# A change to a kernel

A Trainium2 kernel in raw Bass for eight cores. Each change is traced through the code before it is run; then its result is given, and at the end why.

## The inputs

The reference program's inputs, by name, type and shape, before any split over the cores:

~~~text
x: float32 [16, 56, 56, 384]
L0_conv_w_h: float32 [384, 384]
L0_conv_b_h: float32 [384]
L0_conv_w_c: float32 [384, 384]
L0_conv_b_c: float32 [384]
L0_conv_w_r1: float32 [384, 96]
L0_conv_b_r1: float32 [96]
L0_conv_w_r2: float32 [96, 1152]
L0_conv_b_r2: float32 [1152]
L0_conv_w_p: float32 [384, 384]
L0_conv_b_p: float32 [384]
~~~

## The kernel

This version passes the check below. Parts that the changes do not touch are left out, as marked.

~~~python
import numpy as np
import concourse.bass as bass
from concourse import mybir
from contextlib import ExitStack
WINDOW_W, WINDOW_C = 5, 20
LOW, HIGH = WINDOW_C // 2, WINDOW_C - WINDOW_C // 2 - 1
SHIFT_PERIOD = 8
SHIFTS = (-2, -1, 0, 1, 2, 1, 0, -1)
MOVED = tuple(r for r in range(SHIFT_PERIOD) if SHIFTS[r])
STILL = tuple(r for r in range(SHIFT_PERIOD) if not SHIFTS[r])
GROUPS = 32
EPS = 1e-5
TINY = 2.0 ** -63
P = 128
CORES = 8
ERF_TOP = (-2.72614225801306e-10, 2.77068142495902e-08, -2.10102402082508e-06, -5.69250639462346e-05,
           -7.34990630326855e-04, -2.95459980854025e-03, -1.60960333262415e-02)
ERF_LOW = (0.0, 0.0, -1.45660718464996e-05, -2.13374055278905e-04, -1.68282697438203e-03,
           -7.37332916720468e-03, -1.42647390514189e-02)
def geometry(shape):
    B, H, W, C = shape
    g = dict(B=B, H=H, W=W, C=C, KT=C // P, NPX=H * W, ROWS=8)
    g["PITCH"] = W + 2
    g["CHUNKS"] = H // g["ROWS"]
    g["CPX"] = g["ROWS"] * W
    return g
def edge_rows(C):
    KT, rows, at = C // P, [], 0
    for k in range(KT - 1):
        rows.append((k, P - LOW, LOW, at))
        at += LOW
    for k in range(1, KT):
        rows.append((k, 0, HIGH, at))
        at += HIGH
    return rows, at
def channel_slabs(C):
    KT, each = C // P, P // SHIFT_PERIOD
    def block(t, r):
        return [t * P + q * SHIFT_PERIOD + r for q in range(each)]
    last = [block(KT - 1, r) for r in MOVED]
    more = SHIFT_PERIOD - len(MOVED)
    slabs = [sum([block(t, r) for r in MOVED] + last[more * t:more * (t + 1)], []) for t in range(KT - 1)]
    rest = sum(last[more * (KT - 1):], [])
    return slabs, rest, [c for c in range(C) if c % SHIFT_PERIOD in STILL]
def constant_blob(g):
    C, KT, W, H = g["C"], g["KT"], g["W"], g["H"]
    blobs, at = ([], []), {}
    def put(name, a, blob=0):
        full = np.zeros((P, a.shape[1]), np.float32)
        full[:a.shape[0]] = a
        n = sum(b.shape[1] for b in blobs[blob])
        blobs[blob].append(full)
        at[name] = (n, n + a.shape[1])
# ... lines 54 to 61 left out
    for m, members in enumerate(slabs + [3 * rest]):
        for k in range(KT):
            near = same[k * P:(k + 1) * P][:, members]
            if near.any():
                put(f"slab{k}{m}", np.pad(near, ((0, 0), (0, P - len(members)))), 1)
    box = ((c[:, None] >= c[None, :] - LOW) & (c[:, None] <= c[None, :] + HIGH)).astype(np.float64)
    rows, _ = edge_rows(C)
    for m in range(KT):
        edge = np.zeros((P, P))
        for k, first, count, row in rows:
            if abs(k - m) == 1:
                part = box[k * P + first:k * P + first + count, m * P:(m + 1) * P]
                edge[row:row + count] = part
# ... lines 75 to 92 left out
    def __init__(self, eng, sem, per_image, image):
        self.eng, self.sem, self.per, self.base, self.k = eng, sem, per_image, per_image * image, 0
    def __call__(self, ins):
        self.k += 1
        ins.then_inc(self.sem, 1)
    def settle(self):
        self.eng.wait_ge(self.sem, self.base + self.k)
    def then(self, ins):
        self(ins)
        self.settle()
    def end(self):
        assert self.k == self.per, (self.k, self.per)
def build(nc, g, at, xP, whT, whsT, wcT, w_p, w_r1, w_r2, vecs, blob, ones, outP):
    f32, f16, bf16 = mybir.dt.float32, mybir.dt.float16, mybir.dt.bfloat16
    ALU, ACT, AX = mybir.AluOpType, mybir.ActivationFunctionType, mybir.AxisListType
    B, H, W, C, KT, NPX = (g[k] for k in ("B", "H", "W", "C", "KT", "NPX"))
    ROWS, CHUNKS, CPX, PITCH = (g[k] for k in ("ROWS", "CHUNKS", "CPX", "PITCH"))
    assert B == 2
    CQ = w_r1.shape[1]
    BANK = 512
    HALO = 2 * W
    SLAB = ROWS * PITCH
    LEAD = WINDOW_W
    ROW = LEAD + SLAB
    WS = 64.0
    GM = KT * CHUNKS
    NF = 2 * KT
    SLOT = (0, 1, 2, 0, 1, 2, 1)
    SLOTS = 3
    USES = [SLOT.count(s) for s in range(SLOTS)]
    slabs, rest, still = channel_slabs(C)
    FULL, REST = len(slabs), len(rest)
    REST_K = 3 * REST
    NH = FULL * P + REST_K
    EACH = P // SHIFT_PERIOD
    STILL_AT, STILL_STEP = STILL[0], STILL[1] - STILL[0]
    XG0, XG1, XH, XA = 14, 15, 12, 10
    READS = ((0, 1, 2, 3, 4, 5, 6), (6, 5, 4, 0, 1, 2, 3))
    STAGED = (4, 5, 6)
    EDGES, EDGE_N = edge_rows(C)
    LOWROW = P // 2
    EDGE_K = LOWROW + EDGE_N
    x_v = xP.rearrange("b n p (t q) -> b n p t q", t=KT)
    out_v = outP.rearrange("b n p (t q) -> b n p t q", t=KT)
    ctx = ExitStack()
    with ctx:
        def sb(name, shape, dt=f32):
            return ctx.enter_context(nc.sbuf_tensor(name, shape, dt))
        def sem(name):
            return ctx.enter_context(nc.semaphore(name))
        cst = sb("cst", [P, blob.shape[1]])
        one16 = sb("one16", [P, 2 * ones.shape[1]], bf16)
        parts = dict(wh=KT * (NH + len(still)), wcc=2 * KT * C, wp16=KT * C, wr2=KT * P * 3, r_h=KT * CQ, r_c=KT * CQ)
        arena = sb("arena", [P, sum(parts.values())])
        def part_of_arena(name):
            a = 0
            for other, n in parts.items():
                if other == name:
                    return arena[:, a:a + n]
                a += n
# ... lines 153 to 164 left out
        w16 = sb("w16", [P, B, NF, 2, C], f16)
# ... lines 166 to 171 left out
        x1 = sb("x1", [P, CHUNKS, KT, ROW])
# ... lines 173 to 177 left out
        edge = sb("edge", [P, 2, 2, SLAB])
        def ratio_rows(flat):
            return flat.rearrange("p (t n) -> p t n", t=KT)
        ratios = [ratio_rows(a) for a in (
            w16[:, 0, :, :, :].rearrange("p f k c -> p (f k c)").bitcast(f32)[:, 0:KT * ROW],
            xin[:, :, :, :].rearrange("p s t q -> p (s t q)")[:, 0:KT * ROW],
            stg_flat[:, KT * SLAB:KT * (SLAB + ROW)])]
        image1_sums = [ratio_rows(arena[:, c * KT * SLAB:(c + 1) * KT * SLAB]) for c in range(4)]
        image1_sums += [ratio_rows(stg_flat[:, 0:KT * SLAB])]
        image1_sums += [hl[:, :, part, 0:2 * SLAB].bitcast(f32) for part in range(2)]
        first_x = [xin[:, c, :, :] for c in range(2)]
        first_x += [sums[:, :, :, :, :].rearrange("p b q t n -> p (b q t n)")[
            :, c * KT * CPX:(c + 1) * KT * CPX].rearrange("p (t q) -> p t q", t=KT) for c in range(4)]
        first_x += [ratio_rows(stg_flat[:, 0:KT * CPX])]
        st0 = sb("st0", [P, KT, CHUNKS, 6])
        st1 = sb("st1", [P, KT, CHUNKS, 6])
        mp0 = sb("mp0", [P, KT, 3, 2])
        mp1 = sb("mp1", [P, KT, 3, 2])
        gs0 = sb("gs0", [P, 2 * KT, 2])
        gs1 = sb("gs1", [P, KT, 2])
        tmp0 = sb("tmp0", [P, 2 * KT])
        tmp1 = sb("tmp1", [P, KT])
# ... lines 200 to 225 left out
        yb = sb("yb", [P, KT])
# ... lines 227 to 229 left out
        ps_md = ctx.enter_context(nc.psum_tensor("ps_md", [P, 4, BANK], f32))
        ps_nums = ctx.enter_context(nc.psum_tensor("ps_nums", [P, KT, BANK], f32))
# ... lines 232 to 235 left out
        ps_p = ctx.enter_context(nc.psum_tensor("ps_p", [P, BANK], f32))
        fold_ps = [*ps_num, *ps_den]
        spare_edge = sh[:, :, :, :].rearrange("p s k n -> p (s k n)")
        E_N = 2 * SLAB
        second = ratio_rows(spare_edge[:, 4 * E_N:4 * E_N + 2 * KT * ROW].bitcast(f32))
        def squares(done):
            return second if done >= CHUNKS and (done - CHUNKS) % 2 == 0 else xq
        def squares_last(done):
            return max((d + 1 for d in range(done) if squares(d) is squares(done)), default=0)
# ... lines 245 to 249 left out
        def buffer(done):
            return buffers[done % 2 if done < CHUNKS else (2, 3, 1, 0)[(done - CHUNKS) % 4]]
        def window_sums(done):
            return buffer(done)[0][:, 0, :, :] if done < CHUNKS else image1_sums[done - CHUNKS]
        def last_use(done):
            return max((d for d in range(done) if buffer(d)[0] is buffer(done)[0]), default=None)
        def lent(t, start, n, parts=P):
            return x1_flat[0:parts, t * NPX + start:t * NPX + start + n]
        def by_tile(a):
            return a.rearrange("p (t n) -> p t n", t=KT)
        wh_in, wp_in = (by_tile(lent(n, 0, KT * C)) for n in range(2))
        wr1 = by_tile(lent(0, 2 * KT * C, KT * CQ))
        def k(name, parts=P):
            a, b = at[name]
            return cst[0:parts, a:b]
        def k16(name):
            a, b = at[name]
            return one16[:, a:b]
# ... lines 268 to 273 left out
        stat1_ps = ps_p[:, 96:96 + 6 * KT].rearrange("p (m s) -> p m s", s=6)
        def rows_of(a, lead):
            return a[:, lead:lead + SLAB].rearrange("p (r w) -> p r w", w=PITCH)[:, :, 0:W]
        def high(a):
            return a.bitcast(bf16).rearrange("p (n h) -> p n h", h=2)[:, :, 1]
        def windows(a):
            return a.rearrange("p (r w) -> p r w", w=PITCH)[:, :, WINDOW_W // 2:WINDOW_W // 2 + W]
        def shifted(eng, slot, times):
            eng.wait_ge(s_sh[slot], 16 * len(MOVES) * times)
            eng.wait_ge(s_shr[slot], 16 * len(REST_MOVES) * times)
        def folded(c):
            return (REST_K if c == FULL else P), (KT + c if c < KT else c - KT)
        def staged(img, d):
            return img > 0 and d in STAGED
        def x_chunk(img, d, part):
            if staged(img, d):
                return stg[:, STAGED.index(d), :, part, :]
            return hl[:, :, part, HALO + d * CPX:HALO + (d + 1) * CPX]
        def x_loaded(img, c):
            return xin[:, c % 2, :, :] if img else first_x[c]
        def x1_rows(kt, c):
            return rows_of(x1[:, c, kt, :], LEAD)
        def ratio_tile(done, n):
            return rows_of(ratio(done)[:, n, :], LEAD)
        def ratio_all(done):
            return ratio(done)[:, :, LEAD:ROW].rearrange("p t (r w) -> p t r w", w=PITCH)[:, :, :, 0:W]
        def all_pixels(banks):
            return banks[:, :, 0:CPX].rearrange("p t (r w) -> p t r w", w=W)
        def pixels(bank):
            return bank.rearrange("p (r w) -> p r w", w=W)
        def ratio(done):
            return ratios[done % len(ratios)]
        s_const = sem("small_const_loaded")
        s_big = sem("ident_and_band_loaded")
        s_edge = sem("edge_matrices_loaded")
# ... lines 309 to 363 left out
        s_fl = sem("fold_low")
        s_mm = sem("projected")
        s_yb = sem("mean_taken_off")
        s_me = sem("x1_written")
        s_st1 = sem("x1_stats_written")
        s_stc = sem("staged_copied")
        s_x1z = sem("x1_pads_cleared")
        s_rz = sem("ratio_pads_cleared")
        s_s = [sem(f"sums_written{b}") for b in range(B)]
        s_fix = sem("cut_sums_completed")
        s_q = sem("squares_written")
        s_qw = sem("square_sums_written")
        s_tap = sem("cut_windows_scaled")
        s_sq = sem("sums_squared")
        s_e = [sem(f"edges_copied{b}") for b in range(2)]
        s_ep = [sem(f"edges_copied_by_pool{b}") for b in range(2)]
        s_el = sem("edges_low_written")
        s_den = sem("den_ready")
        s_num = sem("num_ready")
        s_ln = sem("log_written")
        s_rec = sem("reciprocal_written")
# ... lines 385 to 389 left out
        def wait(eng, s, value):
            if value > 0:
                eng.wait_ge(s, value)
        ROUND_READ = ("read:0 read:1 read:2 read:3 read:4 read:5 read:6 moments0 lost norm0 hidden gate bias",)
        ROUND_FOLD = ("fold:0 late:5 fold:1 late:6 fold:2 fold:3 fold:4 fold:5",)
        ROUND_FIRST = (
# ... lines 396 to 398 left out
            "project:3.0 keep:3.0 read:4 project:3.1 keep:3.1 read:5 project:3.2 keep:3.2",
            "project:4.0 keep:4.0 read:6 project:4.1 keep:4.1 moments0 lost project:4.2 keep:4.2",
            "project:5.0 keep:5.0 norm0 project:5.1 keep:5.1 project:5.2 keep:5.2 hidden",
            "project:6.0 keep:6.0 gate shift:2 project:6.1 keep:6.1 bias project:6.2 keep:6.2",
        )
        ROUND_BOTH = (
            "staged moments1 fold:0 fold:1 norm1 fold:2 fold:3 fold:4 fold:5 clear square:0 fix:0 ssq:0 energy:0 edges:0 "
            "project:0.0 keep:0.0 square:1 project:0.1 keep:0.1 fix:1 project:0.2 keep:0.2 edge:0 ssq:1 energy:1 edges:1 "
            "window:0@2 project:1.0 keep:1.0 project:1.1 keep:1.1 project:1.2 keep:1.2 window:1@2 edge:1",
        ) + tuple(
            f"tile:{c}.0 tile:{c}.1 tile:{c}.2 window:{c + 2} square:{c + 2} project:{c + 2}.0 keep:{c + 2}.0 "
            f"fix:{c + 2} energy:{c + 2} project:{c + 2}.1 keep:{c + 2}.1 ssq:{c + 2} edges:{c + 2} "
            f"project:{c + 2}.2 keep:{c + 2}.2 " + (f"window:{c + 2}@2 edge:{c + 2}" if c < CHUNKS - 3 else "")
            for c in range(CHUNKS - 2))
        LEFT = CHUNKS - 2
        END = CHUNKS - 1
        ROUND_LAST = (
            f"moments1 tile:{LEFT}.0@1 norm1 tile:{LEFT}.1@1 square:0 edge:{END}@1 fix:0 tile:{LEFT}.2@1 ssq:0 energy:0 "
            f"edges:0 window:{END} tile:{END}.0@1 fix:1 square:1 edge:0 tile:{END}.1@1 tile:{END}.2@1 ssq:1 energy:1 "
            f"edges:1 fix:2 square:2",
        ) + tuple(f"dens:{c} nums:{c} logs:{c} energy:{c + 2} edge:{c + 1} ssq:{c + 2} edges:{c + 2} ratio:{c} "
                  f"fix:{c + 3} square:{c + 3}" for c in range(CHUNKS))
        BY_CHUNK = ("square", "window", "fix", "ssq", "energy", "edges", "edge", "tile", "dens", "nums", "logs", "ratio")
        def items(words, i):
            for word in " ".join(words).split():
                word, _, img = word.partition("@")
                what, _, at_ = word.partition(":")
                c, _, n = at_.partition(".")
                c, n = int(c or 0), int(n or 0)
                if what not in BY_CHUNK or c < CHUNKS:
                    yield (what, c, n), int(img or i)
        def rounds(do):
            for words, i in ((ROUND_READ, -1), (ROUND_FOLD, 0), (ROUND_FIRST, 0), (ROUND_BOTH, 1), (ROUND_LAST, 2)):
                for it, img in items(words, i):
                    do(it, img)
        BY_POOL = (0, 1, 2, 4)
        LATE = (5, 6)
        LAST_SLAB = [name for name in at if name.startswith("slab")][-1]
        block = ctx.enter_context(nc.Block())
        def shift(eng, i, c, moves, ready):
            same = [d for d in range(CHUNKS) if SLOT[d] == SLOT[c]]
            prev = [d for d in same if d < c]
            if prev:
                eng.wait_ge(s_mm, GM * i + KT * (prev[-1] + 1))
            elif i:
                eng.wait_ge(s_mm, GM * (i - 1) + KT * (same[-1] + 1))
            for place, row, parts, tiles, src_parts in moves:
                a = HALO + c * CPX - SHIFTS[place] * W
                eng.dma_start(sh[row:row + EACH, SLOT[c], parts, 2:2 + CPX],
                              hl[place:P:SHIFT_PERIOD, tiles, src_parts, a:a + CPX]).then_inc(ready[SLOT[c]], 16)
        MOVES, REST_MOVES = [], []
# ... lines 450 to 457 left out
        def shifts(eng, what, c, n, i, moves, ready):
            if what == "moments0" and i < 0:
                eng.wait_ge(s_pf, CHUNKS)
                eng.wait_ge(s_pl, len(BY_POOL))
                shift(eng, 0, 1, moves, ready)
            elif what == "hidden":
                eng.wait_ge(s_pad, i + 2)
                shift(eng, i + 1, 0, moves, ready)
                if i < 0:
                    shift(eng, 0, 2, moves, ready)
            elif what == "shift":
                eng.wait_ge(s_pf, CHUNKS * (i + 2))
                shift(eng, i + 1, c, moves, ready)
            elif what == "staged":
                shift(eng, i, 1, moves, ready)
            elif what == "project" and n == KT - 1:
                for d in [d for d in range(c + 1, CHUNKS) if SLOT[d] == SLOT[c]][:1]:
                    if i:
                        eng.wait_ge(s_stc, 16 * len(STAGED))
                    shift(eng, i, d, moves, ready)
        def copy_edges(eng, i, c, rows, copied):
            done = CHUNKS * (i - 1) + c
            if i == B:
                eng.wait_ge(s_zero, 3 + 1 + 2)
            wait(eng, s_el, done - 1)
            eng.wait_ge(s_sq, done + 1)
            eng.wait_ge(s_tap, done + 1)
            for kt, first, count, row in rows:
                eng.dma_start(buffer(done)[1][row:row + count, :, :],
                              buffer(done)[0][first:first + count, :, kt, :]).then_inc(copied[done % 2], 16)
        @block.sync
        def _(sp):
            def load_x(c):
                sp.dma_start(first_x[c], x_v[0, READS[0][c]]).then_inc(s_x0[c], 16)
            def load_w(dst, src, ready):
                sp.dma_start(dst, src.rearrange("(t p) n -> p t n", p=P)).then_inc(ready, 16)
            def load_ones(first, last, ready):
                a, b = at[first][0], at[last][1]
                sp.dma_start(one16[:, a:b].bitcast(f32), ones[:, a // 2:b // 2]).then_inc(ready, 16)
            for c in range(4):
                load_x(c)
# ... lines 499 to 501 left out
            small = at["small"][1]
            sp.dma_start(cst[:, 0:small], blob[:, 0:small]).then_inc(s_const, 16)
            sp.dma_start(vec[:, :], vecs).then_inc(s_vec, 16)
            for c in range(5, CHUNKS):
                load_x(c)
            load_ones("group00", LAST_SLAB, s_one)
            load_w(wc[:, :, :], wcT, s_wc)
            sp.dma_start(wr2, w_r2.rearrange("p (s n) -> p s n", s=3)).then_inc(s_w2, 16)
            load_w(wp_in, w_p, s_wp)
            load_w(wh[:, :, :], whsT, s_ws)
            sp.dma_start(cst[:, small:], blob[:, small:]).then_inc(s_big, 16)
            load_ones("edge0", f"edge{KT - 1}", s_edge)
            def do(it, i):
                what, c, n = it
                if what == "read" and i >= 0 and c + 2 < CHUNKS:
                    img = i + 1
                    sp.wait_ge(s_pf, CHUNKS * img + c + 1)
                    sp.dma_start(xin[:, c % 2, :, :], x_v[img, READS[img][c + 2]]).then_inc(s_x[c % 2], 16)
                elif what == "fold" and i == 0 and c == NF - 1:
                    sp.wait_ge(s_f, NF)
                    for r in range(2):
                        sp.dma_start(xin[:, r, :, :], x_v[1, READS[1][r]]).then_inc(s_x[r], 16)
                elif what == "staged":
                    sp.wait_ge(s_mm, GM * i)
                    for m, d in enumerate(STAGED):
                        a = HALO + d * CPX
                        sp.dma_start(hl[:, :, :, a:a + CPX], stg[:, m, :, :, :]).then_inc(s_stc, 16)
                elif what == "edges":
                    copy_edges(sp, i, c, EDGES if i < B else EDGES[0::2], s_e)
                elif what == "ratio" and c == CHUNKS - 1:
                    for kt in range(KT):
                        sp.wait_ge(s_out, kt + 1)
                        sp.dma_start(out_v[i - 1, c][:, kt, :],
                                     ratio(CHUNKS * (i - 1) + c)[:, kt, :]).then_inc(s_last, 16)
                elif what == "keep" and n == KT - 1 and (i, c) != (B - 1, CHUNKS - 1):
                    sp.wait_ge(s_me, GM * i + KT * (c + 1))
                    sp.dma_start(out_v[i, c], x1[:, c, :, :]).then_inc(s_st[c], 16)
                shifts(sp, what, c, n, i, MOVES, s_sh)
            rounds(do)
            for c in range(CHUNKS):
                sp.wait_ge(s_st[c], 16 * (B if c < CHUNKS - 1 else B - 1))
            for b in range(len(ratios)):
                sp.wait_ge(s_acc[b], 16 * len(range(b, CHUNKS * B - 1, len(ratios))))
            sp.wait_ge(s_last, 16 * KT)
        @block.gpsimd
        def _(pool):
            def clear_pads(a, done):
                nc.gpsimd.memset(a[:, :, 0:LEAD], 0.0).then_inc(done, 1)
                nc.gpsimd.memset(a[:, :, LEAD:ROW].rearrange("p m (r w) -> p m r w", w=PITCH)[:, :, :, W:PITCH],
                                 0.0).then_inc(done, 1)
            nc.gpsimd.memset(tinyc[:, :], TINY).then_inc(s_zero, 1)
            nc.gpsimd.memset(xq[:, :, :], 0.0).then_inc(s_zero, 1)
            nc.gpsimd.memset(edge[:, :, :, :], 0.0).then_inc(s_zero, 1)
            def do(it, i):
                what, c, n = it
                if what == "moments1" and i == B:
                    pool.wait_ge(s_mm, GM * B)
                    for free in [second, *(ed for _, ed in buffers[2:])]:
                        nc.gpsimd.memset(free, 0.0).then_inc(s_zero, 1)
                elif what == "clear":
                    pool.wait_ge(s_mm, GM)
                    pool.wait_ge(s_f, NF * B)
                    pool.wait_ge(s_stc, 16 * len(STAGED))
                    for r in ratios:
                        clear_pads(r, s_rz)
                elif what == "tile" and n == KT - 1:
                    done = CHUNKS * (i - 1) + c
                    pool.wait_ge(s_rat, KT * (done + 1))
                    pool.wait_ge(s_st[c], 16 * i)
                    pool.dma_start(out_v[i - 1, c], ratio(done), accum_op=ALU.add).then_inc(s_acc[done % len(ratios)], 16)
                elif what == "edges" and i == B:
                    copy_edges(pool, i, c, EDGES[1::2], s_ep)
                elif what == "ratio" and c < CHUNKS - 1:
                    done = CHUNKS * (i - 1) + c
                    pool.wait_ge(s_st[c], 16 * i)
                    pool.wait_ge(s_rat, GM + KT * (c + 1))
                    pool.dma_start(out_v[i - 1, c], ratio(done), accum_op=ALU.add).then_inc(s_acc[done % len(ratios)], 16)
                elif what == "read" and i < 0:
                    if c in BY_POOL:
                        pool.wait_ge(s_hi, c + 1)
                        nc.gpsimd.tensor_tensor(x_chunk(0, READS[0][c], 1), first_x[c], x_chunk(0, READS[0][c], 0),
                                                ALU.subtract).then_inc(s_pl, 1)
                elif what == "gate" and i < 0:
                    pool.wait_ge(s_sR, 3)
                    pool.wait_ge(s_wlo, 1)
                    clear_pads(x1[:, :, :, :].rearrange("p c t n -> p (c t) n"), s_x1z)
                shifts(pool, what, c, n, i, REST_MOVES, s_shr)
            rounds(do)
        def rstd_start(act, s_v, s_l, s_r, var, lnv, rs, i):
            act.wait_ge(s_v, i + 1)
            nc.scalar.activation(lnv[:, :], var[:, :], ACT.Ln).then_inc(s_l, 1)
            act.wait_ge(s_l, i + 1)
            nc.scalar.activation(rs[:, :], lnv[:, :], ACT.Exp, scale=-0.5).then_inc(s_r, 1)
        @block.scalar
        def _(act):
            nc.scalar.preload_act_table_set("natural_log_exp_and_others")
            def branch(s, dst, f):
                act.wait_ge(s_sR, 1 + 2 * s)
                nc.scalar.activation(dst[:, :, :], by_tile(ps_num[s][:, 0:KT * CQ]), ACT.Copy,
                                     scale=f).then_inc(s_rw, 1)
            def do(it, i):
# ... lines 603 to 650 left out
                elif what == "read":
# ... lines 652 to 660 left out
                    if img and not staged(img, d):
                        act.wait_ge(s_mm, GM * i + KT * (d + 1))
                        for e in ((0, 1) if d == 0 else (d + 1,)):
                            nth = sum(1 for f in range(e) if SLOT[f] == SLOT[e])
# ... lines 665 to 668 left out
                elif what == "keep":
                    m = KT * c + n
                    act.wait_ge(s_mm, GM * i + m + 1)
                    if c == 0:
                        act.wait_ge(s_yb, KT * i + n + 1)
                    if n == 0 and i:
                        act.wait_ge(s_st[c], 16)
                    if i:
                        act.wait_ge(s_s[0], KT * c + n + 1)
                        act.wait_ge(s_q, KT * c + n + 1)
                    a = 1 if c == 0 else 0
                    nc.scalar.activation(x1_rows(n, c), pixels(ps_m[m % 2][:, a:a + CPX]), ACT.Identity,
                                         bias=yb[:, n:n + 1], scale=1.0 / WS).then_inc(s_me, 1)
                elif what == "square":
                    done = CHUNKS * (i - 1) + c
                    act.wait_ge(s_c1, XG1 * i)
                    wait(act, s_qw, KT * squares_last(done))
                    if done == CHUNKS:
                        act.wait_ge(s_zero, 3 + 1 + 2)
                    for kt in range(KT):
                        nc.scalar.activation(rows_of(squares(done)[:, kt, :], LEAD), x1_rows(kt, c), ACT.Square,
                                             bias=nb1[:, kt:kt + 1], scale=rs1[:, kt:kt + 1]).then_inc(s_q, 1)
                elif what == "ssq":
                    done = CHUNKS * (i - 1) + c
                    act.wait_ge(s_fix, done + 1)
                    if i == B:
                        act.wait_ge(s_mm, GM * B)
                        if last_use(done) is not None:
                            act.wait_ge(s_num, KT * (last_use(done) + 1))
                    for kt in range(KT):
                        ins = nc.scalar.activation(buffer(done)[0][:, 0, kt, :], window_sums(done)[:, kt, :], ACT.Square,
                                                   bias=nb5[:, kt:kt + 1], scale=rs1[:, kt:kt + 1])
                    ins.then_inc(s_sq, 1)
                elif what == "tile":
                    done = CHUNKS * (i - 1) + c
# ... lines 704 to 734 left out
        def newton(step, var, rs, tmp):
            step.then(nc.vector.tensor_tensor(tmp[:, :], rs[:, :], rs[:, :], ALU.mult))
            step.then(nc.vector.scalar_tensor_tensor(tmp[:, :], var[:, :], -0.5, tmp[:, :], ALU.mult, ALU.mult))
            step.then(nc.vector.scalar_tensor_tensor(rs[:, :], tmp[:, :], 1.5, rs[:, :], ALU.add, ALU.mult))
        @block.vector
        def _(dve):
            chains = {}
            def bias_sum():
                dve.wait_ge(s_vec, 16)
                nc.vector.tensor_scalar(bias2[:, :], cols[:, 0, :], 2.0, None, ALU.mult).then_inc(s_sRc, 1)
                dve.wait_ge(s_sRc, 1)
                nc.vector.tensor_tensor(bias2[:, :], bias2[:, :], cols[:, 1, :], ALU.add).then_inc(s_sRc, 1)
            def setup():
                dve.wait_ge(s_sR, 2)
                nc.vector.tensor_tensor(hconst[:, :], hc_ps, br1[:, :], ALU.add).then_inc(s_sRc, 1)
                dve.wait_ge(s_sRc, 3)
            def in_parts(step, mp):
                halves = high(mp[:, :, :, :].rearrange("p t k s -> p (t k s)")).rearrange(
                    "p (t k s) -> p t k s", k=3, s=2)
                step.then(nc.vector.tensor_tensor(mp[:, :, 1, :], mp[:, :, 0, :], halves[:, :, 0, :], ALU.subtract))
                return nc.vector.tensor_tensor(mp[:, :, 2, :], mp[:, :, 1, :], halves[:, :, 1, :], ALU.subtract)
            def joined(step, gs, ps, share):
                step.then(nc.vector.tensor_reduce(gs[:, :, :], ps.rearrange("p m (k s) -> p m s k", s=2), AX.X,
                                                  ALU.add))
                step.then(nc.vector.tensor_scalar(gs[:, :, :], gs[:, :, :], share, None, ALU.mult))
            def moments(step, st, mp, tmp):
                for kt in range(KT):
                    ins = nc.vector.bn_aggr(mp[:, kt, 0, :], st[:, kt, :, :].rearrange("p c s -> p (c s)"))
                step.then(ins)
                step.then(nc.vector.tensor_tensor(tmp[:, 0:KT], mp[:, :, 0, 0], mp[:, :, 0, 0], ALU.mult))
                step.then(nc.vector.tensor_tensor(mp[:, :, 0, 1], mp[:, :, 0, 1], tmp[:, 0:KT], ALU.add))
            def do(it, i):
# ... lines 767 to 900 left out
                elif what == "fold":
                    m = fold_ps[c % len(fold_ps)]
                    if c >= KT:
                        dve.wait_ge(s_f, NF * i + c + 1)
                        dve.wait_ge(s_big, 16)
                        kt = c - KT
                        d = m[:, kt * P:(kt + 1) * P]
                        nc.vector.scalar_tensor_tensor(d, ident, sd0[:, kt:kt + 1], d, ALU.mult,
                                                       ALU.add).then_inc(s_fd, 1)
                    dve.wait_ge(s_fh, NF * i + c + 1)
                    n, q = folded(c)
                    a, b, part = (REST, 2 * REST, 0) if c == FULL else (0, n, 1)
                    nc.vector.scalar_tensor_tensor(w16[a:b, i, c, part, :], m[a:b, 0:C], rsw[a:b, q:q + 1],
                                                   w16[a:b, i, c, 0, :], ALU.mult, ALU.subtract).then_inc(s_fl, 1)
                elif what == "keep":
                    m = KT * c + n
                    if c == 0:
                        dve.wait_ge(s_mm, GM * i + m + 1)
                        wait(dve, s_me, GM * i)
                        dve.wait_ge(s_br, i + 1)
                        nc.vector.tensor_scalar(yb[:, n:n + 1], ps_m[m % 2][:, 0:1], -1.0 / WS, bsum[:, n:n + 1],
                                                ALU.mult, ALU.add).then_inc(s_yb, 1)
                    dve.wait_ge(s_me, GM * i + m + 1)
                    if m == 0:
                        dve.wait_ge(s_x1z, 2)
                    nc.vector.bn_stats(st1[:, n, c, :], x1[:, c, n, LEAD:ROW]).then_inc(s_st1, 1)
                elif what == "moments1":
                    j = i - 1
                    step = Steps(dve, s_c1, XG1, j)
                    dve.wait_ge(s_st1, GM * (j + 1))
                    moments(step, st1, mp1, tmp1)
                    in_parts(step, mp1).then_inc(s_m1, 1)
                    chains["x1"] = step
                elif what == "norm1":
                    j = i - 1
                    step = chains["x1"]
                    dve.wait_ge(s_g1, j + 1)
                    joined(step, gs1, stat1_ps, GROUPS / C * (SLAB / CPX))
                    step.then(nc.vector.tensor_tensor(var1[:, :], gs1[:, :, 0], gs1[:, :, 0], ALU.mult))
                    step.then(nc.vector.tensor_tensor(var1[:, :], gs1[:, :, 1], var1[:, :], ALU.subtract))
                    nc.vector.tensor_scalar(var1[:, :], var1[:, :], 0.0, EPS, ALU.max, ALU.add).then_inc(s_v1, 1)
                    dve.wait_ge(s_r1, j + 1)
                    newton(step, var1, rs1, tmp1)
                    step.then(nc.vector.tensor_tensor(nb1[:, :], gs1[:, :, 0], rs1[:, :], ALU.mult))
# ... lines 945 to 948 left out
                    step.settle()
                    step.end()
                elif what == "window":
                    done = CHUNKS * (i - 1) + c
                    dve.wait_ge(s_me, GM * (i - 1) + KT * (c + 1))
                    if done < 2:
                        dve.wait_ge(s_hi, CHUNKS)
                        dve.wait_ge(s_pl, len(BY_POOL))
                        dve.wait_ge(s_late, len(LATE))
                    elif done < CHUNKS:
                        dve.wait_ge(s_num, KT * (last_use(done) + 1))
                    elif done == CHUNKS:
                        dve.wait_ge(s_fl, NF * B)
                    for kt in range(KT):
                        nc.vector.tensor_tensor_scan(window_sums(done)[:, kt, :], x1[:, c, kt, LEAD:ROW],
                                                     x1[:, c, kt, 0:SLAB], 0.0, ALU.add,
                                                     ALU.subtract).then_inc(s_s[i - 1], 1)
                elif what == "fix":
                    done = CHUNKS * (i - 1) + c
# ... lines 968 to 975 left out
                elif what == "energy":
                    done = CHUNKS * (i - 1) + c
                    if i == B:
                        dve.wait_ge(s_mm, GM * B)
                        if last_use(done) is not None:
                            dve.wait_ge(s_num, KT * (last_use(done) + 1))
                    for kt in range(KT):
                        dve.wait_ge(s_q, KT * done + kt + 1)
                        nc.vector.tensor_tensor_scan(buffer(done)[0][:, 1, kt, :], squares(done)[:, kt, LEAD:ROW],
                                                     squares(done)[:, kt, 0:SLAB], 0.0, ALU.add,
                                                     ALU.subtract).then_inc(s_qw, 1)
                    dve.wait_ge(s_qw, KT * (done + 1))
                    cut = buffer(done)[0][:, 1, :, :].rearrange("p t (r w) -> p t r w", w=PITCH)
                    for side in range(2):
                        a = WINDOW_W // 2 + side * (W - 2)
                        ins = nc.vector.tensor_tensor(
                            cut[:, :, :, a:a + 2], cut[:, :, :, a:a + 2],
                            k("taps")[:, 2 * side:2 * side + 2].unsqueeze(1).unsqueeze(1).to_broadcast(
                                [P, KT, ROWS, 2]), ALU.mult)
                    ins.then_inc(s_tap, 1)
                elif what == "edge":
                    done = CHUNKS * (i - 1) + c
                    both = [d for d in range(done % 2, done + 1, 2)]
                    later = [d for d in both if d >= CHUNKS]
                    dve.wait_ge(s_e[done % 2], 16 * (len(EDGES) * (len(both) - len(later)) + len(EDGES[0::2]) * len(later)))
                    wait(dve, s_ep[done % 2], 16 * len(EDGES[1::2]) * len(later))
                    up, down = (buffer(done)[1][a:a + LOWROW, :, :].rearrange("p q n -> p (q n)") for a in (0, LOWROW))
                    nc.vector.tensor_tensor(high(down), up, high(up), ALU.subtract).then_inc(s_el, 1)
                elif what == "tile":
                    m = KT * (CHUNKS * (i - 1) + c) + n
# ... lines 1006 to 1010 left out
                elif what == "ratio":
                    done = CHUNKS * (i - 1) + c
                    dve.wait_ge(s_num, KT * (done + 1 if c < CHUNKS - 1 else done))
                    dve.wait_ge(s_rec, GM + c + (1 if c < CHUNKS - 1 else 0))
                    for n in range(KT):
                        if c == CHUNKS - 1:
                            dve.wait_ge(s_num, KT * done + n + 1)
                            dve.wait_ge(s_rec, GM + c + n + 1)
                        r = ratio_tile(done, n)
                        nc.vector.scalar_tensor_tensor(r, pixels(ps_num[n][:, 0:CPX]), TINY, r, ALU.add,
# ... lines 1021 to 1026 left out
        def _(pe):
            def group_moments(dst, mp, kinds):
                for q, (kind, m) in enumerate((kind, m) for kind in kinds for m in range(KT)):
                    near = [t for t in range(KT) if f"{kind}{t}{m}" in at]
                    for t in near:
                        last = nc.tensor.matmul(dst[:, q, :], k16(f"{kind}{t}{m}"),
                                                high(mp[:, t, :, :].rearrange("p k s -> p (k s)")),
                                                start=(t == near[0]), stop=(t == near[-1]))
                return last
            def branch(s, src):
                for n in range(KT):
                    for t in range(KT):
                        last = nc.tensor.matmul(ps_num[s][:, n * CQ:(n + 1) * CQ], src[:, t, n * P:(n + 1) * P],
                                                wr1[:, t, :], start=(t == 0), stop=(t == KT - 1))
                last.then_inc(s_sR, 1)
            def bank(done, n, q):
                if q:
                    return (ps_dens[:, n, :] if done >= CHUNKS else ps_den[(KT * done + n) % 2])[:, 0:CPX]
                return ps_num[n][:, 0:CPX]
            def own_channels(done, n, q):
                m = KT * done + n
                if done < CHUNKS and q:
                    wait(pe, s_ln, m - 1)
                elif done < CHUNKS:
                    wait(pe, s_rat, m - KT + 1)
                nc.tensor.matmul(bank(done, n, q), k("band32"), windows(buffer(done)[0][:, q, n, :]), start=True,
                                 stop=False)
            def near_channels(done, n, q):
                edges = buffer(done)[1]
                nc.tensor.matmul(bank(done, n, q), k16(f"edge{n}")[0:EDGE_K, :], windows(high(edges[0:EDGE_K, q, :])),
                                 start=False, stop=True).then_inc(s_den if q else s_num, 1)
            def keep_busy(times, a):
                for _ in range(times):
                    nc.tensor.matmul(ps_m[0][:, 0:CPX], a[:, 0:P], a[:, P:P + CPX], start=True, stop=True)
# ... lines 1061 to 1069 left out
            def do(it, i):
# ... lines 1071 to 1121 left out
                elif what == "project":
# ... lines 1123 to 1138 left out
                    for t, (f, wpart, xpart) in enumerate(terms):
                        if m == 0 and wpart == xpart:
                            pe.wait_ge(s_fl, NF * i + f + 1)
                        k_rows, _ = folded(f)
                        rhs = (sh[0:k_rows, SLOT[c], 2 * f + xpart, 2 - e:2 + CPX] if f < KT
# ... lines 1144 to 1146 left out
                    last.then_inc(s_mm, 1)
                elif what == "tile":
                    done = CHUNKS * (i - 1) + c
                    if n == 0:
                        pe.wait_ge(s_sq, done + 1)
                        pe.wait_ge(s_tap, done + 1)
                        if done == 0:
                            pe.wait_ge(s_fl, NF * B)
                            pe.wait_ge(s_big, 16)
                            pe.wait_ge(s_edge, 16)
                        pe.wait_ge(s_el, done + 1)
                    for q in (1, 0):
                        own_channels(done, n, q)
                        near_channels(done, n, q)
                elif what == "dens":
                    done = CHUNKS * (i - 1) + c
                    pe.wait_ge(s_tap, done + 1)
                    if c == 0:
                        pe.wait_ge(s_me, GM * B)
                    pe.wait_ge(s_ln, GM + c)
                    for n in range(KT):
                        own_channels(done, n, 1)
# ... lines 1169 to 1171 left out
                elif what == "nums":
                    done = CHUNKS * (i - 1) + c
                    pe.wait_ge(s_sq, done + 1)
                    pe.wait_ge(s_rat, GM + KT * c)
                    if c == CHUNKS - 1:
# ... lines 1177 to 1185 left out
def kernel(x, L0_conv_w_h, L0_conv_b_h, L0_conv_w_c, L0_conv_b_c, L0_conv_w_r1, L0_conv_b_r1, L0_conv_w_r2,
# ... lines 1187 to 1190 left out
    B, H, W, C = x.shape
# ... lines 1192 to 1194 left out
    n, KT, q = g["CHUNKS"], g["KT"], g["CPX"]
# ... lines 1196 to 1210 left out
    args = {name: nc.dram_tensor(f"in_{name}", a.shape, mybir.dt.from_np(a.dtype), kind="ExternalInput").ap()
            for name, a in cores[0].items()}
    row = WINDOW_W + g["ROWS"] * g["PITCH"]
    args["outP"] = nc.dram_tensor("out_xP", (per, n, P, KT * row), mybir.dt.float32, kind="ExternalOutput").ap()
    build(nc, g, at, **args)
    arrays = [{f"in_{name}": a for name, a in one.items()} for one in cores]
    done = run_bass_kernel_spmd(nc, arrays, core_ids=list(range(CORES))).results
# ... lines 1218 to 1221 left out
~~~

## The check

Each version is built for the chip and then run in the instruction-level simulator with its race detector on. The run must end, and the outputs must be finite and agree with the reference within bounds. A version can fail by a data race, a semaphore race, a deadlock, NaN or inf, wrong values, a read of memory that it has not written, or a refusal by the build. The simulator fills memory that was never written with NaN and refuses most reads of bytes that still belong to an earlier tile.

## Change 1, to the kernel above

~~~diff
--- before.py
+++ after.py
@@ -65,6 +65,7 @@
             if near.any():
                 put(f"slab{k}{m}", np.pad(near, ((0, 0), (0, P - len(members)))), 1)
     box = ((c[:, None] >= c[None, :] - LOW) & (c[:, None] <= c[None, :] + HIGH)).astype(np.float64)
+    put("band", box[0:P, 0:P], 1)
     rows, _ = edge_rows(C)
     for m in range(KT):
         edge = np.zeros((P, P))
@@ -126,7 +127,7 @@
     NH = FULL * P + REST_K
     EACH = P // SHIFT_PERIOD
     STILL_AT, STILL_STEP = STILL[0], STILL[1] - STILL[0]
-    XG0, XG1, XH, XA = 14, 15, 12, 10
+    XG0, XG1, XH, XA = 14, 14, 12, 10
     READS = ((0, 1, 2, 3, 4, 5, 6), (6, 5, 4, 0, 1, 2, 3))
     STAGED = (4, 5, 6)
     EDGES, EDGE_N = edge_rows(C)
@@ -185,12 +186,16 @@
         image1_sums = [ratio_rows(arena[:, c * KT * SLAB:(c + 1) * KT * SLAB]) for c in range(4)]
         image1_sums += [ratio_rows(stg_flat[:, 0:KT * SLAB])]
         image1_sums += [hl[:, :, part, 0:2 * SLAB].bitcast(f32) for part in range(2)]
+        low = [ratio_rows(a.bitcast(bf16)) for a in (
+            arena[:, 4 * KT * SLAB:4 * KT * SLAB + KT * SLAB // 2],
+            w16[:, 0, :, :, :].rearrange("p f k c -> p (f k c)").bitcast(f32)[:, KT * ROW:KT * ROW + KT * SLAB // 2])]
         first_x = [xin[:, c, :, :] for c in range(2)]
         first_x += [sums[:, :, :, :, :].rearrange("p b q t n -> p (b q t n)")[
             :, c * KT * CPX:(c + 1) * KT * CPX].rearrange("p (t q) -> p t q", t=KT) for c in range(4)]
         first_x += [ratio_rows(stg_flat[:, 0:KT * CPX])]
         st0 = sb("st0", [P, KT, CHUNKS, 6])
-        st1 = sb("st1", [P, KT, CHUNKS, 6])
+        st1 = sb("st1", [P, KT, 2, CHUNKS])
+        squared = sb("squared", [P, CPX], bf16)
         mp0 = sb("mp0", [P, KT, 3, 2])
         mp1 = sb("mp1", [P, KT, 3, 2])
         gs0 = sb("gs0", [P, 2 * KT, 2])
@@ -375,6 +380,7 @@
         s_qw = sem("square_sums_written")
         s_tap = sem("cut_windows_scaled")
         s_sq = sem("sums_squared")
+        s_lo = sem("num_sums_low_written")
         s_e = [sem(f"edges_copied{b}") for b in range(2)]
         s_ep = [sem(f"edges_copied_by_pool{b}") for b in range(2)]
         s_el = sem("edges_low_written")
@@ -402,13 +408,13 @@
             "project:6.0 keep:6.0 gate shift:2 project:6.1 keep:6.1 bias project:6.2 keep:6.2",
         )
         ROUND_BOTH = (
-            "staged moments1 fold:0 fold:1 norm1 fold:2 fold:3 fold:4 fold:5 clear square:0 fix:0 ssq:0 energy:0 edges:0 "
-            "project:0.0 keep:0.0 square:1 project:0.1 keep:0.1 fix:1 project:0.2 keep:0.2 edge:0 ssq:1 energy:1 edges:1 "
+            "staged moments1 fold:0 fold:1 norm1 fold:2 fold:3 fold:4 fold:5 clear square:0 fix:0 ssq:0 energy:0 low:0 edges:0 "
+            "project:0.0 keep:0.0 square:1 project:0.1 keep:0.1 fix:1 project:0.2 keep:0.2 edge:0 ssq:1 energy:1 edges:1 low:1 "
             "window:0@2 project:1.0 keep:1.0 project:1.1 keep:1.1 project:1.2 keep:1.2 window:1@2 edge:1",
         ) + tuple(
             f"tile:{c}.0 tile:{c}.1 tile:{c}.2 window:{c + 2} square:{c + 2} project:{c + 2}.0 keep:{c + 2}.0 "
             f"fix:{c + 2} energy:{c + 2} project:{c + 2}.1 keep:{c + 2}.1 ssq:{c + 2} edges:{c + 2} "
-            f"project:{c + 2}.2 keep:{c + 2}.2 " + (f"window:{c + 2}@2 edge:{c + 2}" if c < CHUNKS - 3 else "")
+            f"project:{c + 2}.2 keep:{c + 2}.2 low:{c + 2} " + (f"window:{c + 2}@2 edge:{c + 2}" if c < CHUNKS - 3 else "")
             for c in range(CHUNKS - 2))
         LEFT = CHUNKS - 2
         END = CHUNKS - 1
@@ -418,7 +424,7 @@
             f"edges:1 fix:2 square:2",
         ) + tuple(f"dens:{c} nums:{c} logs:{c} energy:{c + 2} edge:{c + 1} ssq:{c + 2} edges:{c + 2} ratio:{c} "
                   f"fix:{c + 3} square:{c + 3}" for c in range(CHUNKS))
-        BY_CHUNK = ("square", "window", "fix", "ssq", "energy", "edges", "edge", "tile", "dens", "nums", "logs", "ratio")
+        BY_CHUNK = ("low", "square", "window", "fix", "ssq", "energy", "edges", "edge", "tile", "dens", "nums", "logs", "ratio")
         def items(words, i):
             for word in " ".join(words).split():
                 word, _, img = word.partition("@")
@@ -535,6 +541,7 @@
                                      ratio(CHUNKS * (i - 1) + c)[:, kt, :]).then_inc(s_last, 16)
                 elif what == "keep" and n == KT - 1 and (i, c) != (B - 1, CHUNKS - 1):
                     sp.wait_ge(s_me, GM * i + KT * (c + 1))
+                    sp.wait_ge(s_x1z, 2)
                     sp.dma_start(out_v[i, c], x1[:, c, :, :]).then_inc(s_st[c], 16)
                 shifts(sp, what, c, n, i, MOVES, s_sh)
             rounds(do)
@@ -678,7 +685,11 @@
                         act.wait_ge(s_q, KT * c + n + 1)
                     a = 1 if c == 0 else 0
                     nc.scalar.activation(x1_rows(n, c), pixels(ps_m[m % 2][:, a:a + CPX]), ACT.Identity,
-                                         bias=yb[:, n:n + 1], scale=1.0 / WS).then_inc(s_me, 1)
+                                         bias=yb[:, n:n + 1], scale=1.0 / WS,
+                                         accum_out=st1[:, n, 0, c:c + 1]).then_inc(s_me, 1)
+                    act.wait_ge(s_me, GM * i + m + 1)
+                    nc.scalar.activation(pixels(squared[:, :]), x1_rows(n, c), ACT.Square,
+                                         accum_out=st1[:, n, 1, c:c + 1]).then_inc(s_st1, 1)
                 elif what == "square":
                     done = CHUNKS * (i - 1) + c
                     act.wait_ge(s_c1, XG1 * i)
@@ -920,22 +931,19 @@
                         dve.wait_ge(s_br, i + 1)
                         nc.vector.tensor_scalar(yb[:, n:n + 1], ps_m[m % 2][:, 0:1], -1.0 / WS, bsum[:, n:n + 1],
                                                 ALU.mult, ALU.add).then_inc(s_yb, 1)
-                    dve.wait_ge(s_me, GM * i + m + 1)
-                    if m == 0:
-                        dve.wait_ge(s_x1z, 2)
-                    nc.vector.bn_stats(st1[:, n, c, :], x1[:, c, n, LEAD:ROW]).then_inc(s_st1, 1)
                 elif what == "moments1":
                     j = i - 1
                     step = Steps(dve, s_c1, XG1, j)
                     dve.wait_ge(s_st1, GM * (j + 1))
-                    moments(step, st1, mp1, tmp1)
+                    step.then(nc.vector.tensor_reduce(mp1[:, :, 0, :], st1[:, :, :, :], AX.X, ALU.add))
+                    step.then(nc.vector.tensor_scalar(mp1[:, :, 0, :], mp1[:, :, 0, :], 1.0 / NPX, None, ALU.mult))
                     in_parts(step, mp1).then_inc(s_m1, 1)
                     chains["x1"] = step
                 elif what == "norm1":
                     j = i - 1
                     step = chains["x1"]
                     dve.wait_ge(s_g1, j + 1)
-                    joined(step, gs1, stat1_ps, GROUPS / C * (SLAB / CPX))
+                    joined(step, gs1, stat1_ps, GROUPS / C)
                     step.then(nc.vector.tensor_tensor(var1[:, :], gs1[:, :, 0], gs1[:, :, 0], ALU.mult))
                     step.then(nc.vector.tensor_tensor(var1[:, :], gs1[:, :, 1], var1[:, :], ALU.subtract))
                     nc.vector.tensor_scalar(var1[:, :], var1[:, :], 0.0, EPS, ALU.max, ALU.add).then_inc(s_v1, 1)
@@ -952,6 +960,7 @@
                     done = CHUNKS * (i - 1) + c
                     dve.wait_ge(s_me, GM * (i - 1) + KT * (c + 1))
                     if done < 2:
+                        dve.wait_ge(s_x1z, 2)
                         dve.wait_ge(s_hi, CHUNKS)
                         dve.wait_ge(s_pl, len(BY_POOL))
                         dve.wait_ge(s_late, len(LATE))
@@ -993,6 +1002,13 @@
                             k("taps")[:, 2 * side:2 * side + 2].unsqueeze(1).unsqueeze(1).to_broadcast(
                                 [P, KT, ROWS, 2]), ALU.mult)
                     ins.then_inc(s_tap, 1)
+                elif what == "low":
+                    done = CHUNKS * (i - 1) + c
+                    dve.wait_ge(s_sq, done + 1)
+                    dve.wait_ge(s_fl, NF * B)
+                    S = buffer(done)[0][:, 0, :, :].rearrange("p t n -> p (t n)")
+                    nc.vector.tensor_tensor(low[done % 2].rearrange("p t n -> p (t n)"), S, high(S),
+                                            ALU.subtract).then_inc(s_lo, 1)
                 elif what == "edge":
                     done = CHUNKS * (i - 1) + c
                     both = [d for d in range(done % 2, done + 1, 2)]
@@ -1049,8 +1065,13 @@
                     wait(pe, s_ln, m - 1)
                 elif done < CHUNKS:
                     wait(pe, s_rat, m - KT + 1)
-                nc.tensor.matmul(bank(done, n, q), k("band32"), windows(buffer(done)[0][:, q, n, :]), start=True,
-                                 stop=False)
+                S = buffer(done)[0]
+                if done < CHUNKS and q == 0:
+                    nc.tensor.matmul(bank(done, n, q), k16("band"), windows(high(S[:, q, n, :])), start=True, stop=False)
+                    nc.tensor.matmul(bank(done, n, q), k16("band"), windows(low[done % 2][:, n, :]), start=False,
+                                     stop=False)
+                else:
+                    nc.tensor.matmul(bank(done, n, q), k("band32"), windows(S[:, q, n, :]), start=True, stop=False)
             def near_channels(done, n, q):
                 edges = buffer(done)[1]
                 nc.tensor.matmul(bank(done, n, q), k16(f"edge{n}")[0:EDGE_K, :], windows(high(edges[0:EDGE_K, q, :])),
@@ -1150,6 +1171,8 @@
                     if n == 0:
                         pe.wait_ge(s_sq, done + 1)
                         pe.wait_ge(s_tap, done + 1)
+                        if done < CHUNKS:
+                            pe.wait_ge(s_lo, done + 1)
                         if done == 0:
                             pe.wait_ge(s_fl, NF * B)
                             pe.wait_ge(s_big, 16)
~~~

### Trace

1. The diff in order.
- `put("band", box[0:P, 0:P], 1)`: 128 new columns in blob 1, behind the slabs.
- `XG1` goes from 15 to 14.
- `low`: two bf16 views, one in `arena` and one in `w16[:, 0]`.
- `st1` becomes [P, KT, 2, CHUNKS]; `squared` is a new [P, 448] bf16 tensor; `s_lo` is a new semaphore.
- `low:` words enter ROUND_BOTH and BY_CHUNK.
- SP `keep` gains a wait on `s_x1z`.
- ACT `keep` gains `accum_out`, a wait on `s_me` and a Square that raises `s_st1`.
- DVE `keep` loses `bn_stats` and two waits.
- `moments1` uses a reduce and a scale; the share in `norm1` changes.
- `window` waits on `s_x1z`; DVE gets `low`.
- PE `own_channels` splits numerators into two bf16 matmuls; `tile` waits on `s_lo`.

2. Sizes. The words show KT = 3, so C = 384. Seven chunks of eight rows give H = 56. Taking W = 56 as well, PITCH = 58, SLAB = 464, ROW = 469, CPX = 448, GM = 21, NF = 6. Growth is 256 bytes for band, 896 for `squared`, and `st1` shrinks by 336: small.

3. Does `XG1` = 14 match the chain? The old chain had three steps in `moments`, one counted in `in_parts`, two in `joined`, two for var1, three in `newton`, one for nb1: 12. The left-out lines must supply three to reach 15. Now two steps replace the three in `moments`, giving 14. `act.wait_ge(s_c1, XG1 * i)` uses the same name. Counts agree.

4. Are the statistics right? ACT stores a sum and a sum of squares over 448 pixels per chunk. The reduce over the last axis gives [P, 3, 2], times 1/NPX: mean and mean square. The old mean ran over 464 columns with zero pads, hence SLAB/CPX; dropping that factor matches division by NPX. `mp1[:, :, 0, 1]` was already E[x²] after the old add. The accumulator operands are fp32. The algebra agrees.

5. Is `st1` overwritten for image 1 while DVE reads image 0? ACT's `square:0` waits for `s_c1` at 14, after the reduce, and precedes `keep:0.0` in ACT's stream. Its FIFO orders the later write. `s_st1` now has ACT alone as its producer, 21 increments per image, and `moments1` waits for 21 and 42. The Square reading `x1_rows` waits for `s_me` at GM*i+m+1, the count its own Identity produces. The next write of `squared` follows a wait for the next Identity, which ACT's FIFO places behind the previous Square. No cycle arises.

6. Which users lost `s_x1z` through DVE? The store of x1 sends the pads; it now has `sp.wait_ge(s_x1z, 2)`. The first window also has the wait. ACT touches interiors only. The Pool increments follow `s_sR` and `s_wlo` in the read round, before any `keep`, so the waits can be met. Image 1's yb rewrite still has `wait(dve, s_me, GM * i)`.

7. Does `low[0]` land on live data? It is arena 5568 to 6264. Image sums end at 4*1392 = 5568, so they are disjoint. Arena weights wh, wcc, wp16 take 1344 + 2304 + 1152 and end at 4800; `wr2` takes 1152, to 5952, so the view covers its tail and reduction weights beyond. `low` waits `s_fl` at 12, all folds of both images, which needs the gates already computed. The view is inside the arena if r_h and r_c together reach 312 columns; CQ is an input shape, and slicing past the arena's end would affect the build.

8. Does `low[1]` land on live weights? `w16[:, 0]` holds 6*2*384 fp16, or 2304 f32 columns. The view is 1407 to 2103, behind `ratios[0]`, which ends at 1407. Image 0's projections must be finished: DVE passed `s_st1` at 21 in `moments1`, and ACT raises that after `s_mm` 21. Ordered. 696 f32 columns give 1392 bf16, exactly 3*464.

9. Reuse of `low`. For done = 0 and 1 there is no earlier reader. For done = 2, `window:2` waits `s_num` at 3*(0+1) = 3, so tile 0's numerators are complete, before DVE reaches `low:2`. For done = 6, the window waits for 3*5 = 15, tile 4. PE completes matmuls in program order, so both band matmuls precede the counted edge matmul. Closed by the `last_use` wait.

10. Is `low` placed where its wait can be met? `low:0` needs `s_sq` 1; ACT's ssq needs `s_fix` 1, which DVE's `fix:0` supplies earlier. `low:1` likewise. For c+2, ACT reaches ssq after `keep` n = 1, whose project precedes it on PE; DVE's `low:{c+2}` follows. PE's `tile` waits `s_lo` done+1, and the DVE word is in the preceding round. `tile` for done = 5 and 6 in ROUND_LAST need 6 and 7; the tuple gives low 2 to 6. No deadlock.

11. Accumulation flags: first band matmul `start=True`, second `start=False`, edge `start=False, stop=True`. One group per bank; the first clears the bits, as the Trainium skill's PSUM page demands. Operands are bf16 on both sides and lie in SBUF. Legal.

12. Who writes the stationary operand `k16("band")`? `k16` returns `one16[:, a:b]` with `at["band"]`. `put` appends at the current end of blob 1, so band starts at `at[LAST_SLAB][1]`: the slab loop ends immediately before the new line. Edge matrices are computed after it, so `at["edge0"][0]` is at least 128 columns further.

13. The loads into `one16` as printed: `load_ones("group00", LAST_SLAB, s_one)` copies up to `at[LAST_SLAB][1]`. `LAST_SLAB` is the last name beginning with `slab`; "band" does not qualify. `load_ones("edge0", f"edge{KT - 1}", s_edge)` begins at `at["edge0"][0]`. The 128 columns between belong to neither. Before the change the two ranges could meet; now the gap is precisely band.

14. Could something else fill it? The lines left out of SP (499 to 501) are untouched by the diff and stand in the initial loads; no existing name denotes band. `s_big` loads `cst`, a different tensor holding `band32`. No printed memset touches `one16`. The waits on `s_big` and `s_edge` before tile 0 therefore cover bytes other than these.

15. First reader: `tile:0.0`, where q = 1 still uses `band32`, then q = 0 issues the matmul with `k16("band")`. All 128 partitions of the operand are unwritten, on every schedule.

16. Weighing. The chain count, the statistics, the reuse of `low` and the semaphore order close. The gap in the loads does not: the first bf16 numerator matmul reads 128 columns of `one16` that no transfer fills. Those bytes would be the simulator's NaN, and NaN in the outputs would be a consequence, but the unwritten read is met first. Forecast: a read of never-written memory at tile 0, numerator.

Verdict before the run: it reads memory that it has not written, or goes out of bounds (chance of passing: 4 in 100).

### Result

The version read memory that it had not written, or went out of bounds.

~~~text
RuntimeError: Attempt to read data for sbuf tensor one16 (id: 7) accessed memory that's uninitialized
~~~

## Trying a fix

Steps 12 to 15 found this fault: `one16` in the message is the tensor behind `k16("band")`, whose 128 columns lie between the two `load_ones` ranges. A repair can load them before tile 0. The second load suits, because PE already waits there for `s_edge` 16.

~~~diff
--- before.py
+++ after.py
@@ -517,5 +517,5 @@
             load_w(wh[:, :, :], whsT, s_ws)
             sp.dma_start(cst[:, small:], blob[:, small:]).then_inc(s_big, 16)
-            load_ones("edge0", f"edge{KT - 1}", s_edge)
+            load_ones("band", f"edge{KT - 1}", s_edge)
             def do(it, i):
                 what, c, n = it
~~~

The load now runs from the start of band to the end of the last edge matrix, still one transfer with one increment of 16, so no count changes. The start stays even if the old end of the slabs was even, and the tensor does not grow. The first reader follows the `s_edge` wait. What remains is a fault that the first one hid, in the `low` views, the new statistics or the numerical bounds; the trace found none there. Chance of passing: 88 in 100.

The patched version passed the check.

The run confirms that filling band's 128 columns suffices for the simulator's check; the patched version was not run on a chip. The patch cures the fault: the wait for `s_edge` 16 that PE already had now ends only after the weights have landed. It drops no part of the change and adds no wait. Ending the first load at "band" would be another place to mend, if PE waits for `s_one` before tile 0, which the printed lines do not show. The try rests on left-out lines in one point: that the edge matrices are put in the blob right behind band. The pass agrees with it.

## Why change 1 failed

The rule comes from the code and the message: every column read from `one16` must lie in some load, and a new name in the packed blob gets no load of its own. Before the change no matmul read a `band` from `one16`; the numerators used `band32` from `cst`.

The message does not name the instruction. The patch only adds columns to a load, from the start of band to the start of `edge0`, and the message is gone, so the unwritten bytes lay there. The matmuls with `k16("band")` are the only printed readers of them.

On a chip (not run), the code gives those weights no writer. The matmuls would use whatever SBUF held, so image 0's numerators would depend on leftovers.

The trace in hindsight. The forecast was right, by the right cause. Steps 12 to 15 decided it, and they hold. Step 10 is loose in one place: for chunks 0 to 4 the `low` word and the `tile` word both stand in ROUND_BOTH, and from chunk 1 on `low` comes two strings before its `tile`, not in "the preceding round". The order it concludes still holds.

Recounted: arena view 5568 to 6264, `w16` view 1407 to 2103, `XG1` 14, `s_num` 3 and 15, `low` words 0 to 6.

Step 3 infers three chain steps from left-out lines. Step 7 leaves the arena's end open. Step 12 infers where the edge matrices are put, and step 14 assumes that left-out SP lines load nothing there. Step 2 takes W = 56. The result supports 12 and 14. The pass of the patched version, with only that load changed, answers for the simulator the doubts in 3 and 7.

To carry over. When a constant is added to a packed blob that is copied to SBUF by named ranges, check that all its columns are covered by those ranges or by a load added for it, and that its first reader is ordered after the loads that cover it.
